# A change to a kernel

A Trainium2 kernel in raw Bass. Each change is traced through the code before it is run; then its result is given, and at the end why.

## The inputs

From the reference program:

~~~python
kernel_name = 'mk_adj_preln_d4_adj_r2_b240e2'
~~~

The reference program's inputs, by name, type and shape:

~~~text
x: float32 [8192, 128]
adj: int32 [8192, 8192]
L0_gnn_W: float32 [128, 128]
L0_gnn_a: float32 [256, 1]
L1_gnn_W: float32 [128, 128]
L1_gnn_a: float32 [256, 1]
L2_gnn_W: float32 [128, 128]
L2_gnn_a: float32 [1, 4, 64]
L3_gnn_W: float32 [128, 128]
L3_gnn_a: float32 [256, 1]
~~~

## The kernel

This version passes the check below. Parts that the changes do not touch are left out, as marked.

~~~python
from contextlib import ExitStack
import concourse.bass as bass
from concourse import mybir
ALU = mybir.AluOpType
ACT = mybir.ActivationFunctionType
AX = mybir.AxisListType
F32 = mybir.dt.float32
BF16 = mybir.dt.bfloat16
U8 = mybir.dt.uint8
U16 = mybir.dt.uint16
U32 = mybir.dt.uint32
I32 = mybir.dt.int32
P = 128
EPS = 1e-5
ALPHA = 0.2
THR = 1e-4
BIG = 2.0 ** 100
FLOOR = -2.0 ** 90
ROUND = 12582912.0
SLOTS = 16
HEADS = [1, 1, 4, 1]
SMALL = [2, 2, 1]
BIG_QUAD = len(SMALL)
BIG_SLOTS = [16, 9, 8, 8]
RING = [7, 6, 6, 5, 5, 5, 4, 4, 4]
FIRST_RING = BIG_QUAD + 1
LAST = [3, 3, 3]
FIRST_LAST = FIRST_RING + len(RING)
SLOTS_OF = SMALL + [BIG_SLOTS] + RING + LAST
QMAX = max(RING)
PAIR_RUNS = [(4, 7), (8, 5)]
AFTER_RUNS = 12
R_S, R_NL, R_ID, RW = 128, 132, 148, 152
T_T, T_AUX, T_S, TW = 128, 129, 132, 136
def slots_of(quad, j):
    return BIG_SLOTS[j] if quad == BIG_QUAD else SLOTS_OF[quad]
def score_slots(quad):
    if quad < BIG_QUAD:
        return max(SMALL)
    if quad == BIG_QUAD:
        return SLOTS
    return QMAX if quad < FIRST_LAST else max(LAST)
def gat_kernel(nc, x, adj, W0, a0, W1, a1, W2, a2, W3, a3, out):
    N, F = x.shape
    T = N // P
    QUADS = T // 4
    SMALL_TILES = 4 * BIG_QUAD
    SHIFT = P * SMALL_TILES
    HALF = N // 2
    HP = HALF // 2
    SEG = 512
    SEGS = HP // SEG
    CAND = 2 * SEGS * 8
    NC = SLOTS + 1
    NT = N + 1
    ODD0 = N + 1
    Ws, As = [W0, W1, W2, W3], [a0, a1, a2, a3]
    INST = [(l, h) for l in range(4) for h in range(HEADS[l])]
    rec_d = nc.dram_tensor("records_sorted", (N, RW), F32, kind="Internal").ap()
    tab_d = nc.dram_tensor("tables", (2 * NT, TW), F32, kind="Internal").ap()
    with ExitStack() as ctx:
        def sb(name, shape, dt):
            return ctx.enter_context(nc.sbuf_tensor(name, shape, dt))
        def sem(name):
            return ctx.enter_context(nc.semaphore(name))
        REC = sb("REC", [P, T, RW], F32)
        TBL = sb("TBL", [P, T, TW], F32)
        WA = sb("WA", [P, 4, TW], F32)
        WT = sb("WT", [P, P], F32)
        AV = sb("AV", [P, 4, 8], F32)
        IDN = sb("IDN", [P, P], F32)
        ONE = sb("ONE", [P, P], F32)
        ONEN = sb("ONEN", [P, P], F32)
        ZERO = sb("ZERO", [P, P], F32)
        MEAN = sb("MEAN", [P, F], F32)
        MEANR = sb("MEANR", [1, TW], F32)
        C100 = sb("C100", [P, 1], F32)
        ST = sb("ST", [P, 4, 6], F32)
        MV = sb("MV", [P, 4, 2], F32)
        NM = sb("NM", [P, 4], F32)
        VAR = sb("VAR", [P, T], F32)
        RSTD = sb("RSTD", [P, T], F32)
        NEWT = sb("NEWT", [P, T], F32)
        SEED = sb("SEED", [P, T], I32)
        HN = sb("HN", [P, 4, F], F32)
        HT = sb("HT", [P, 2, F], F32)
        NLU = sb("NLU", [P, T, SLOTS], U32)
        IDU = sb("IDU", [P, T], U32)
        DEGH = sb("DEGH", [P, 2 * T], F32)
        DEG = sb("DEG", [P, T], F32)
        RANKF = sb("RANKF", [P, T], F32)
        RANKU = sb("RANKU", [P, T], U32)
        FLAG = sb("FLAG", [P, 4], F32)
        FLAGI = sb("FLAGI", [P, 1], I32)
        AREA = sb("AREA", [P, 4, HALF], I32)
        AREB = sb("AREB", [P, 8192], F32)
        AREC = sb("AREC", [P, 3712], F32)
        area = AREA[:].rearrange("p a b -> p (a b)")
        def part(base, shape, dt=F32, of=None):
            n = 1
            for s in shape:
                n *= s
            of = area if of is None else of
            v = of[:, base:base + (n if dt in (F32, U32, I32) else n // 2)]
            if dt is not of.dtype:
                v = v.bitcast(dt)
            names = "abcd"[:len(shape)]
            if len(shape) == 1:
                return v
            return v.rearrange(f"p ({' '.join(names)}) -> p {' '.join(names)}",
                               **dict(zip(names, shape)))
        def part_c(base, shape, dt=F32):
            return part(base, shape, dt, AREC[:])
        mask = AREB[:, 0:2048].bitcast(U8).rearrange("p (b n) -> p b n", b=2)
        pair_code = AREB[:, 2048:4096].bitcast(U16)
        code = AREB[:, 4096:8192].rearrange("p (b n) -> p b n", b=2)
        CND = part_c(0, [2, CAND])
        CND2 = part_c(128, [CAND])
        TOP = part_c(192, [4, SLOTS])
        CQ = part_c(256, [4, SLOTS])
        D_R = part_c(320, [4, SLOTS])
        D_T = part_c(384, [4, SLOTS])
        D_ODD = part_c(448, [4, SLOTS])
        D_B = part_c(512, [4, SLOTS])
        D_W = part_c(576, [4, SLOTS])
        D_Q = part_c(640, [4, SLOTS])
# ... lines 127 to 129 left out
        UPPERF = part_c(1024, [P])
        CLS = part(0, [NC, T])
        OH = part(1152, [NC, T])
        OHB = part(2304, [NC, T], BF16)
        TOT = part(2944, [NC, T])
        SC = [part(4096, [NC, T]), part(5248, [NC, T])]
        CT = [part(6400, [NC + 1]), part(6432, [NC + 1])]
        UPPER = part(6464, [P], BF16)
        ONEB = part(6528, [P], BF16)
        CNT = part(6592, [T])
        MIS = part(6656, [T])
        VALID = part(6720, [T, SLOTS])
        DCAP = part(7744, [T])
        RING_BASE = 4 * SLOTS * TW
        G_BIG = part(0, [4, SLOTS, TW])
        G_LAST = [part(b * 4 * max(LAST) * TW, [4, max(LAST), TW]) for b in range(3)]
        G_RING = [part(RING_BASE + b * 4 * QMAX * TW, [4, QMAX, TW]) for b in range(2)]
        G_SMALL = [part(RING_BASE + 4 * QMAX * TW + b * 4 * max(SMALL) * TW, [4, max(SMALL), TW])
                   for b in range(3)]
        def kind_of(quad):
            if quad < BIG_QUAD:
                return quad, G_SMALL[quad]
            if quad == BIG_QUAD:
                return 3, G_BIG
            if quad < FIRST_LAST:
                return 4 + quad % 2, G_RING[quad % 2]
            return quad - FIRST_LAST, G_LAST[quad - FIRST_LAST]
        PR = AREB[:]
        VB = part_c(0, [T, SLOTS])
        SCO = part_c(1024, [4 * SLOTS * 4])
        PRB = part_c(1280, [4 * SLOTS * 4])
        AUX1 = part_c(1536, [4 * SLOTS])
        AUX2 = part_c(1600, [4 * SLOTS])
        MX = part_c(1664, [16])
        Z = part_c(1680, [16])
        RZ = part_c(1696, [16])
        LCNT = part_c(1712, [4])
        TOPA = part_c(1716, [4])
        HH = part_c(1728, [4, F])
        POS = part_c(2240, [4, F])
        NEG = part_c(2752, [4, F])
        EX = sb("EX", [P, 4, F], F32)
        X_ADJ = part(0, [N], I32)
        X_BIAS = part(0, [N])
        X_E = part(N, [N])
        X_T = AREB[:, 0:N]
        X_TC = part_c(0, [T])
        X_TG = part_c(64, [T])
        X_DIAG = part_c(128, [2, P])
        X_ST = part_c(384, [2, 4 * P])
        X_PT = part_c(1408, [2, 4 * P])
        X_M = part_c(2432, [8])
        X_H = part_c(2440, [F])
        X_E1 = part_c(2568, [F])
        def ps(name):
            return ctx.enter_context(nc.psum_tensor(name, [P, 512], F32))
# ... lines 186 to 210 left out
        raw_kept = sem("raw_kept")
        rstd_made = sem("rstd_made")
        tb_made = sem("tb_made")
        mean_made = sem("mean_made")
        meanrow_made = sem("meanrow_made")
# ... lines 216 to 251 left out
        def landed_by(quad):
            return sum(16 * slots_of(k, j) for k in range(quad + 1) if kind_of(k)[0] == kind_of(quad)[0]
                       for j in range(4))
        def landed_in_layer(quad):
            return landed_by(max(k for k in range(QUADS) if kind_of(k)[0] == kind_of(quad)[0]))
        TABLE_DMAS = 16 * (QUADS + 1)
        @block.sync
        def _(sp):
# ... lines 260 to 266 left out
            D = F // 4
# ... lines 268 to 272 left out
            def load_adj(t, h):
                sp.dma_start(AREA[:, h % 4, :], adj[bass.ds(t * P, P), (h % 2) * HALF:(h % 2 + 1) * HALF]
                             ).then_inc(adj_loaded[h % 4], 16)
# ... lines 276 to 281 left out
            def table_rows(l, t, n):
                return tab_d[bass.ds(l % 2 * NT + t * P, n * P), :].rearrange("(t p) w -> p t w", p=P)
            def store_mean(l):
                sp.wait_ge(meanrow_made, l + 1)
                sp.dma_start(tab_d[l % 2 * NT + N:l % 2 * NT + NT, :], MEANR[:]).then_inc(table_stored, 16)
            sp.wait_ge(rank_ready, 1)
            sp.dma_start(table_rows(0, 0, T), TBL[:]).then_inc(table_stored, 16)
            sp.dma_start(table_rows(1, 0, T), TBL[:]).then_inc(table_stored, 16)
            store_mean(0)
            sp.dma_start(tab_d[NT + N:2 * NT, :], MEANR[:]).then_inc(table_stored, 16)
            sp.wait_ge(flag_ready, 1)
            overflow = sp.value_load(FLAGI[0:1, 0:1])
            with sp.If(overflow == 0):
# ... lines 295 to 299 left out
                for l in range(1, 4):
                    with sp.Fori(0, QUADS) as q:
                        sp.wait_ge(tb_made, T * l + 4 * q + 4)
                        sp.dma_start(table_rows(l, 4 * q, 4), TBL[:, bass.ds(4 * q, 4), :]
                                     ).then_inc(table_stored, 16)
                    store_mean(l)
                sp.wait_ge(out_stored, 16 * T)
            with sp.Else():
                for inst in range(len(INST)):
                    with sp.Fori(0, T) as t:
                        sp.wait_ge(x_adj_free, inst * T + t + 1)
                        sp.dma_start(X_ADJ, adj[bass.ds(t * P, P), :]).then_inc(x_adj, 16)
                sp.wait_ge(x_out, 1)
                sp.dma_start(out.rearrange("(t p) f -> p t f", p=P), REC[:, :, 0:F]).then_inc(x_stored, 16)
# ... lines 314 to 316 left out
        def _(pool):
# ... lines 318 to 360 left out
            def gather_layer(l, last):
                pool.wait_ge(table_stored, TABLE_DMAS * l + 64)
                pool.nop(nofuse=True)
                for q in range(QUADS):
# ... lines 365 to 371 left out
                    for j in range(4):
                        for s in range(slots_of(q, j)):
                            t = 4 * q + j
                            pool.indirect_dma_start(
                                buffer[:, j, s, :], None, tab_d, bass.IndirectOffsetOnAxis(ap=NLU[:, t, s:s + 1], axis=0),
                                bounds_check=bound, oob_is_err=False,
                            ).then_inc(gathered[kind], 16)
                    if last and q >= 2:
                        scatter_quad(q - 2)
                if last:
                    scatter_quad(QUADS - 2)
                    scatter_quad(QUADS - 1)
            def scatter_quad(q):
                pool.wait_ge(x_final, q + 1)
                for j in range(4):
                    t = 4 * q + j
                    pool.indirect_dma_start(out, bass.IndirectOffsetOnAxis(ap=IDU[:, t:t + 1], axis=0),
                                            REC[:, t, 0:F], None, bounds_check=row_bound, oob_is_err=False,
                                            ).then_inc(out_stored, 16)
            pool.wait_ge(flag_ready, 1)
            overflow = pool.value_load(FLAGI[0:1, 0:1])
            with pool.If(overflow == 0):
                for t in range(T):
                    pool.indirect_dma_start(rec_d, bass.IndirectOffsetOnAxis(ap=RANKU[:, t:t + 1], axis=0),
                                            REC[:, t, :], None, bounds_check=row_bound, oob_is_err=False,
                                            ).then_inc(rec_scattered, 16)
                pool.wait_ge(lists_ready, 1)
                with pool.Fori(0, 3) as l:
                    gather_layer(l, False)
                gather_layer(3, True)
        @block.tensor
        def _(pe):
# ... lines 404 to 410 left out
            def project(l, no, j, kept):
                pe.wait_ge(hn_made, no + 1)
                nc.tensor.transpose(psT[j % 2][:, 0:P], HN[:, j, :], IDN[:]).then_inc(ht_psum, 1)
                pe.wait_ge(ht_made, no + 1)
                if kept is not None:
                    pe.wait_ge(*kept)
                nc.tensor.matmul(psW[j][:, 0:TW], HT[:, j % 2, :], WA[:, l, :], start=True, stop=True
                                 ).then_inc(wh_made, 1)
            def project_quad(l, q):
                no = T * l + 4 * q
                for j in range(5):
# ... lines 422 to 426 left out
                    if j >= 1:
                        pe.wait_ge(ht_made, no + j)
                        pe.wait_ge(tb_made, no)
                        nc.tensor.matmul(psW[j - 1][:, 0:TW], HT[:, (j - 1) % 2, :], WA[:, l, :],
                                         start=True, stop=True).then_inc(wh_made, 1)
            def average_quad(l, q):
                for j in range(4):
                    pe.wait_ge(tb_made, T * l + 4 * q + j + 1)
                    nc.tensor.matmul(psM[l % 2][:, 0:F], ONEN[:], TBL[:, 4 * q + j, 0:F],
                                     start=type(q) is int and q == 0 and j == 0,
                                     stop=type(q) is int and q == QUADS - 1 and j == 3,
                                     skip_group_check=True).then_inc(mean_made, 1)
            pe.wait_ge(consts, 1)
            for j in range(4):
                project(0, j, j, None)
            with pe.Fori(1, QUADS) as q:
                for j in range(4):
                    project(0, 4 * q + j, j, (raw_kept, 4 * q + j - 3))
# ... lines 445 to 456 left out
            average_quad(0, 0)
            with pe.Fori(1, QUADS - 1) as q:
                average_quad(0, q)
            average_quad(0, QUADS - 1)
# ... lines 461 to 464 left out
            with pe.If(overflow == 0):
                for l in range(1, 4):
                    project_quad(l, 0)
                    average_quad(l, 0)
                    with pe.Fori(1, QUADS - 1) as q:
                        project_quad(l, q)
                        average_quad(l, q)
                    project_quad(l, QUADS - 1)
                    average_quad(l, QUADS - 1)
            with pe.Else():
                pe.nop(nofuse=True).then_inc(x_tb, 1)
                pe.nop(nofuse=True).then_inc(x_tr, 1)
                for inst, (l, h) in enumerate(INST):
                    D = F // HEADS[l]
                    with pe.Fori(0, T // 2) as i:
                        for b in range(2):
                            n = inst * T + 2 * i + b
# ... lines 482 to 484 left out
                            pe.wait_ge(x_tbc, n + 1)
                    with pe.Fori(0, T) as t:
                        no = inst * T + t
                        pe.wait_ge(x_pr, no + 1)
                        nc.tensor.matmul(psM[1][:, 0:D], ZERO[:], ZERO[:, 0:D], start=True, stop=False,
                                         skip_group_check=True)
                        with pe.Fori(0, T // 8) as g:
                            for b in range(2):
                                pe.wait_ge(x_stg, no * (T // 4) + 2 * g + b + 1)
# ... lines 494 to 498 left out
                                for c in range(4):
                                    nc.tensor.matmul(psM[1][:, 0:D], X_PT[:, b, c * P:(c + 1) * P],
                                                     TBL[:, 8 * g + 4 * b + c, h * D:(h + 1) * D],
                                                     start=False, stop=False, skip_group_check=True)
                        nc.tensor.matmul(psM[1][:, 0:D], ZERO[:], ZERO[:, 0:D], start=False, stop=True,
                                         skip_group_check=True).then_inc(x_acc, 1)
                    if h == HEADS[l] - 1 and l < 3:
                        project_quad(l + 1, 0)
                        average_quad(l + 1, 0)
                        with pe.Fori(1, QUADS - 1) as q:
                            project_quad(l + 1, q)
                            average_quad(l + 1, q)
                        project_quad(l + 1, QUADS - 1)
                        average_quad(l + 1, QUADS - 1)
        @block.scalar
        def _(act):
            a = nc.scalar
            for l in range(4):
                act.wait_ge(wt_made, l + 1)
                a.activation(WT[:], psT[0][:, 0:P], ACT.Copy).then_inc(wt_copied, 1)
                act.wait_ge(wa_made, l + 1)
                a.activation(WA[:, l, F:TW], psW[0][:, 0:8], ACT.Copy).then_inc(wa_copied, 1)
            def centre(rows, moments, j):
                act.wait_ge(moments_made, moments)
                a.activation(HN[:, j, :], rows, ACT.Identity, bias=NM[:, j:j + 1]).then_inc(hn_made, 1)
            def rectify(no, j):
                act.wait_ge(ht_psum, no + 1)
                a.activation(HT[:, j % 2, :], psT[j % 2][:, 0:P], ACT.Relu).then_inc(ht_made, 1)
            def keep_raw(t, j):
                act.wait_ge(wh_made, t + 1)
                a.activation(TBL[:, t, :], psW[j][:, 0:TW], ACT.Copy).then_inc(raw_kept, 1)
            def centre_quad(l, q):
                for j in range(4):
                    centre(REC[:, 4 * q + j, 0:F], T + QUADS * l + q + 1, j)
            def rectify_quad(l, q, first=0, last=4):
                for j in range(first, last):
                    no = T * (l + 1) + 4 * q + j
                    if j >= 2:
                        act.wait_ge(wh_made, no - 1)
                    rectify(no, j)
            def keep_quad(l, q):
                act.wait_ge(rstd_made, 2 + QUADS * l + q)
                for j in range(4):
                    t = 4 * q + j
                    act.wait_ge(wh_made, T * (l + 1) + t + 1)
                    a.activation(TBL[:, t, :], psW[j][:, 0:TW], ACT.Copy, scale=RSTD[:, bass.ds(t, 1)]
                                 ).then_inc(tb_made, 1)
            act.wait_ge(consts, 1)
            def make_mask(i, h):
                act.wait_ge(adj_loaded[h % 4], 32 * i + 16 * (h // 4) + 16)
                if not (type(i) is int and h < 2):
                    act.wait_ge(mask_read, 8 * i + h - 1)
                a.activation(mask[:, h % 2, :], AREA[:, h % 4, :], ACT.Sigmoid, bias=C100[:], scale=200.0,
                             accum_out=DEGH[:, bass.ds(8 * i + h, 1)]).then_inc(mask_made, 1)
            def extract_quad(i):
                first = type(i) is int
                for j in range(4):
                    t = 4 * i + j
                    make_mask(i, 2 * j)
                    if not (first and j < 2):
                        keep_raw(t - 2, (j - 2) % 4)
                    if not (first and j < 1):
                        centre(REC[:, t - 1, 0:F], t, (j - 1) % 4)
                    make_mask(i, 2 * j + 1)
                    if not (first and j < 1):
                        rectify(t - 1, (j - 1) % 4)
            extract_quad(0)
            with act.Fori(1, QUADS) as i:
                extract_quad(i)
            keep_raw(T - 2, 2)
            centre(REC[:, T - 1, 0:F], T, 3)
            rectify(T - 1, 3)
            keep_raw(T - 1, 3)
            act.drain()
            act.wait_ge(rstd_made, 1)
            with act.Fori(0, T) as t:
                a.activation(TBL[:, t, :], TBL[:, t, :], ACT.Copy, scale=RSTD[:, bass.ds(t, 1)]).then_inc(tb_made, 1)
            def exp_scores(l, q, k):
                n = 4 * k * HEADS[l]
                act.wait_ge(sc_made, QUADS * l + q + 1)
                a.activation(PRB[:, 0:n], SCO[:, 0:n], ACT.Exp).then_inc(exp_made, 1)
            def exp_negative(l, q):
                act.wait_ge(h_made, QUADS * l + q + 1)
                a.activation(NEG, HH, ACT.Relu, scale=-1.0)
                act.drain()
                a.activation(EX[:], NEG, ACT.Exp, scale=-1.0).then_inc(ex_made, 1)
            act.wait_ge(flag_ready, 1)
            overflow = act.value_load(FLAGI[0:1, 0:1])
            with act.If(overflow == 0):
                for l in range(4):
                    def quad(q):
                        exp_negative(l, q)
                        if l < 3:
                            centre_quad(l, q)
                            rectify_quad(l, q, 0, 2)
                        if type(q) is not int:
                            exp_scores(l, q + 1, QMAX)
                        elif q < QUADS - 1:
                            exp_scores(l, q + 1, score_slots(q + 1))
                        if l < 3:
                            rectify_quad(l, q, 2, 4)
                            keep_quad(l, q)
                    exp_scores(l, 0, score_slots(0))
                    for q in range(FIRST_RING):
                        quad(q)
                    with act.Fori(FIRST_RING, AFTER_RUNS) as q:
                        quad(q)
                    for q in range(AFTER_RUNS, QUADS):
                        quad(q)
            with act.Else():
                for inst, (l, h) in enumerate(INST):
                    D = F // HEADS[l]
                    with act.Fori(0, T // 2) as i:
                        for b in range(2):
                            act.wait_ge(x_tb, inst * T + 2 * i + b + 2)
                            nc.scalar.activation(X_T[:, bass.ds(i * (2 * P) + b * P, P)], psX[b][:, 0:P], ACT.Copy
                                                 ).then_inc(x_tbc, 1)
                    with act.Fori(0, T) as t:
                        no = inst * T + t
                        act.wait_ge(x_sc, no + 1)
                        nc.scalar.activation(X_E, X_E, ACT.Exp, bias=X_M[:, 1:2], accum_out=X_M[:, 2:3]
                                             ).then_inc(x_exp, 1)
                        with act.Fori(0, T // 8) as g:
                            for b in range(2):
                                act.wait_ge(x_tr, no * (T // 4) + 2 * g + b + 2)
                                nc.scalar.activation(X_PT[:, b, :], psX[b][:], ACT.Copy).then_inc(x_trc, 1)
                        act.wait_ge(x_en, no + 1)
                        nc.scalar.activation(X_E1[:, 0:D], X_H[:, 0:D], ACT.Exp).then_inc(x_ex, 1)
                    if h == HEADS[l] - 1 and l < 3:
                        with act.Fori(0, QUADS) as q:
                            centre_quad(l, q)
                            rectify_quad(l, q)
                            keep_quad(l, q)
        def moments(dve, v, q):
            for j in range(4):
                v.bn_stats(ST[:, j, :], REC[:, 4 * q + j, 0:F])
            dve.drain()
            for j in range(4):
                v.bn_aggr(MV[:, j, :], ST[:, j, :])
            dve.drain()
            v.tensor_scalar(NM[:], MV[:, :, 0], -1.0, None, ALU.mult).then_inc(moments_made, 1)
            v.tensor_scalar(VAR[:, bass.ds(4 * q, 4)], MV[:, :, 1], EPS, None, ALU.add)
        def seed_bits(v, t, n, step):
            at = bass.ds(t, n)
            if step == 0:
                v.tensor_scalar(SEED[:, 0:n], VAR[:, at].bitcast(I32), 1, None, ALU.arith_shift_right)
            else:
                v.tensor_scalar(RSTD[:, at].bitcast(I32), SEED[:, 0:n], -1.0, float(0x5F3759DF),
                                ALU.mult, ALU.add)
        def newton(v, t, n, step):
            at = bass.ds(t, n)
            y, u = RSTD[:, at], NEWT[:, 0:n]
            if step == 0:
                return v.tensor_tensor(u, y, y, ALU.mult)
            if step == 1:
                return v.scalar_tensor_tensor(u, u, -0.5, VAR[:, at], ALU.mult, ALU.mult)
            return v.scalar_tensor_tensor(y, u, 1.5, y, ALU.add, ALU.mult)
        def deviations(dve, v, t, n):
            dve.drain()
            for step in range(2):
                seed_bits(v, t, n, step)
                dve.drain()
            for step in range(9):
                last = newton(v, t, n, step % 3)
                if step < 8:
                    dve.drain()
            last.then_inc(rstd_made, 1)
        def fast(dve, v):
            v.memset(area[:, 0:RING_BASE + 8 * QMAX * TW].bitcast(F32), 0.0)
            def read_lists(t, n):
                at = bass.ds(t, n)
                NL = REC[:, at, R_NL:R_NL + SLOTS]
                pads = PRV(n)
# ... lines 672 to 680 left out
            def PRV(n):
                return PR[:, 0:n * SLOTS].rearrange("p (t s) -> p t s", s=SLOTS)
            dve.wait_ge(rec_loaded, 16)
            read_lists(0, SMALL_TILES)
# ... lines 685 to 688 left out
            for l in range(4):
# ... lines 690 to 692 left out
                def quad(q, sample, slots, run):
                    attend(dve, v, l, q, sample, slots)
                    update(dve, v, l, q)
                    if sample < QUADS - 1:
                        scores(dve, v, l, q + 1, sample + 1, run)
                for q in range(FIRST_RING):
                    quad(q, q, max(BIG_SLOTS) if q == BIG_QUAD else slots_of(q, 0), None)
                for first, slots in PAIR_RUNS:
                    with dve.Fori(first, first + 4, 2) as q:
                        for b in range(2):
                            quad(q + b, first + b, slots, first + b + 1)
                for q in range(AFTER_RUNS, QUADS):
                    quad(q, q, slots_of(q, 0), None)
                if l < 3:
                    deviations(dve, v, T - 4, 4)
        def mean_row(dve, v, l):
            dve.wait_ge(mean_made, T * (l + 1))
            v.tensor_copy(MEANR[:, 0:F], psM[l % 2][0:1, 0:F])
            v.memset(MEANR[:, T_AUX:T_AUX + 1], 0.0).then_inc(meanrow_made, 1)
        def scores(dve, v, l, q, sample, run=None):
            H = HEADS[l]
            k = score_slots(sample)
            n = 4 * k * H
            kind, g = kind_of(sample)
            tiles = bass.ds(4 * q, 4)
            sco = SCO[:, 0:n].rearrange("p (j s h) -> p j s h", j=4, h=H)
            per_slot = lambda ap: ap.unsqueeze(2).to_broadcast([P, 4, k, H])
            heads = lambda ap: ap[:, 0:4 * H].rearrange("p (j h) -> p j h", j=4)
            aux1 = AUX1[:, 0:4 * k].rearrange("p (j s) -> p j s", j=4)
            at = None if sample == 0 or l == 3 else 4 * q - 4
            src = REC[:, tiles, R_S:R_S + H] if l == 0 else TBL[:, tiles, T_S:T_S + H]
            if l > 0 and sample == 0:
                dve.wait_ge(tb_made, T * (l + 1))
            if run is None:
                dve.wait_ge(gathered[kind], l * landed_in_layer(q) + landed_by(q))
            else:
                step = (landed_by(run + 2) - landed_by(run)) // 2
                dve.wait_ge(gathered[kind], q * step + (l * landed_in_layer(run) + landed_by(run) - step * run))
            v.tensor_tensor(sco, g[:, :, 0:k, T_T:T_T + H], per_slot(src), ALU.add)
            if l == 1:
                v.tensor_scalar(aux1, g[:, :, 0:k, T_AUX], 0.0, 1.0, ALU.not_equal, ALU.subtract)
            if at is not None:
                seed_bits(v, at, 4, 0)
            dve.drain()
            v.scalar_tensor_tensor(SCO[:, 0:n], SCO[:, 0:n], ALPHA, SCO[:, 0:n], ALU.mult, ALU.max)
            if l == 1:
                v.scalar_tensor_tensor(aux1, aux1, BIG, VB[:, tiles, 0:k], ALU.mult, ALU.add)
            if at is not None:
                seed_bits(v, at, 4, 1)
            dve.drain()
            if l == 1:
# ... lines 744 to 760 left out
            if at is not None:
                last = newton(v, at, 4, 2)
                for step in range(3, 9):
                    dve.drain()
                    last = newton(v, at, 4, step % 3)
                last.then_inc(rstd_made, 1)
        def attend(dve, v, l, q, sample, k):
            H = HEADS[l]
# ... lines 769 to 810 left out
            if l == 1:
                dve.drain()
                summed = v.tensor_tensor(HH, HH, TBL[:, tiles, 0:F], ALU.add)
            summed.then_inc(h_made, 1)
        def update(dve, v, l, q):
            rows = REC[:, bass.ds(4 * q, 4), 0:F]
            dve.drain()
            v.scalar_tensor_tensor(POS, HH, 0.0, rows, ALU.max, ALU.add)
# ... lines 819 to 827 left out
        def dense(dve, v):
            for inst, (l, h) in enumerate(INST):
                D = F // HEADS[l]
                if h == 0:
                    dve.wait_ge(mean_made, T * (l + 1))
                    v.tensor_copy(MEAN[:], psM[l % 2][:, 0:F])
                v.tensor_copy(X_TC, TBL[:, :, T_T + h])
                if l == 1:
                    v.tensor_scalar(X_TG, TBL[:, :, T_AUX], 0.0, 1.0, ALU.not_equal, ALU.subtract)
                    dve.drain()
                    v.scalar_tensor_tensor(X_TC, X_TG, BIG, X_TC, ALU.mult, ALU.add)
                dve.drain()
                with dve.Fori(0, T // 2) as i:
                    for b in range(2):
                        dve.wait_ge(x_tb, inst * T + 2 * i + b + 1)
                        v.tensor_scalar(X_DIAG[:, b, :], IDN[:], X_TC[:, bass.ds(2 * i + b, 1)], None, ALU.mult
                                        ).then_inc(x_diag, 1)
                dve.wait_ge(x_tbc, (inst + 1) * T)
                with dve.Fori(0, T) as t:
                    no = inst * T + t
                    v.memset(X_M[:, 3:4], 0.0).then_inc(x_adj_free, 1)
                    dve.wait_ge(x_adj, 16 * no + 16)
                    v.tensor_scalar(X_BIAS, X_ADJ, 0.0, 1.0, ALU.is_gt, ALU.subtract)
                    v.tensor_scalar(X_E, X_T, TBL[:, t, T_S + h:T_S + h + 1], None, ALU.add)
                    dve.drain()
                    v.scalar_tensor_tensor(X_E, X_E, ALPHA, X_E, ALU.mult, ALU.max)
# ... lines 854 to 869 left out
                    if l == 1:
# ... lines 871 to 876 left out
                        dve.drain()
                        v.tensor_copy(X_H[:, 0:D], TBL[:, t, 0:D]).then_inc(x_pr, 1)
                    else:
                        v.tensor_scalar(X_H[:, 0:D], MEAN[:, h * D:(h + 1) * D], X_M[:, 6:7], None, ALU.mult
                                        ).then_inc(x_pr, 1)
                    dve.drain()
                    with dve.Fori(0, T // 8) as g:
                        for b in range(2):
                            dve.wait_ge(x_tr, no * (T // 4) + 2 * g + b + 1)
                            v.tensor_copy(X_ST[:, b, :], X_E[:, bass.ds(g * (8 * P) + b * (4 * P), 4 * P)]
                                          ).then_inc(x_stg, 1)
                    dve.wait_ge(x_acc, no + 1)
# ... lines 889 to 896 left out
                    dve.drain()
                if h == HEADS[l] - 1 and l < 3:
                    with dve.Fori(0, QUADS) as q:
                        dve.wait_ge(hn_made, T * (l + 1) + 4 * q)
                        moments(dve, v, q)
                        deviations(dve, v, 4 * q, 4)
            v.memset(X_M[:, 0:1], 0.0).then_inc(x_out, 1)
        @block.vector
        def _(dve):
            v = nc.vector
            v.memset(AV[:], 0.0)
            dve.drain()
            v.memset(AV[:, 1, 1:2], 1.0).then_inc(av_set, 1)
            v.memset(ONEN[:], 1.0 / N)
            v.memset(ZERO[:], 0.0)
            v.memset(MEANR[:], 0.0)
            v.memset(C100[:], -100.0).then_inc(consts, 1)
            dve.wait_ge(x_loaded, 16)
            dve.wait_ge(iotas, 5)
            v.tensor_copy(REC[:, :, R_ID], RANKU[:])
            v.memset(REC[:, :, R_ID + 1:RW], 0.0).then_inc(lists_free, 1)
            def codes_of(i, j, half):
                dve.wait_ge(mask_made, 8 * i + 2 * j + half + 1)
                v.tensor_tensor(code[:, half, :], mask[:, half, :].bitcast(U16),
                                pair_code[:, half * HP:(half + 1) * HP], ALU.mult).then_inc(mask_read, 1)
            def candidates(j, half):
                for s in range(SEGS):
                    at = (half * SEGS + s) * 8
                    v.max(CND[:, j % 2, at:at + 8], code[:, half, s * SEG:(s + 1) * SEG])
            def hand_codes(j, first):
                op = v.tensor_copy(CQ[:, j, :], TOP[:, j, :])
                if j == 3:
                    op.then_inc(codes_ready, 1)
            def lists_largest(n):
                dve.wait_ge(decoded, n)
                dve.nop(nofuse=True)
                for j in range(4):
                    v.max(S16[:, j, 0:8], L32[:, j, :])
            def lists_replace():
                for j in range(4):
                    op = v.match_replace(S32[:, j, :], S16[:, j, 0:8], L32[:, j, :], 0.0)
                op.then_inc(lists_free, 1)
            def lists_next():
                for j in range(4):
                    v.max(S16[:, j, 8:16], S32[:, j, :])
            def extract_quad(i):
                first = type(i) is int
                for j in range(4):
                    t = 4 * i + j
                    p1, p2 = (j - 1) % 4, (j - 2) % 4
                    codes_of(i, j, 0)
                    v.bn_stats(ST[:, j, :], REC[:, t, 0:F])
                    dve.drain()
                    candidates(j, 0)
                    if not (first and j < 1):
                        v.max(TOP[:, p1, 0:8], CND[:, p1 % 2, :])
                    if not (first and j < 2):
                        v.max(TOP[:, p2, 8:16], CND2)
                    v.bn_aggr(MV[:, j, :], ST[:, j, :])
                    if not first and j == 3:
                        lists_replace()
                    codes_of(i, j, 1)
                    dve.drain()
                    candidates(j, 1)
                    if not (first and j < 1):
                        v.match_replace(CND2, TOP[:, p1, 0:8], CND[:, p1 % 2, :], 0.0)
                    v.tensor_scalar(NM[:, j:j + 1], MV[:, j, 0:1], -1.0, None, ALU.mult).then_inc(moments_made, 1)
                    v.tensor_scalar(VAR[:, bass.ds(t, 1)], MV[:, j, 1:2], EPS, None, ALU.add)
                    if not first and j == 2:
                        dve.wait_ge(codes_taken, i)
                    if not (first and j < 2):
                        hand_codes(p2, first)
                    if not first and j == 2:
                        lists_largest(i)
                    if not first and j == 3:
                        lists_next()
                        dve.drain()
                        v.tensor_copy(REC[:, bass.ds(4 * i - 4, 4), R_NL:R_NL + SLOTS], S16)
            extract_quad(0)
            with dve.Fori(1, QUADS) as i:
                extract_quad(i)
            dve.drain()
            v.max(TOP[:, 3, 0:8], CND[:, 1, :])
            v.max(TOP[:, 2, 8:16], CND2)
            dve.drain()
            v.match_replace(CND2, TOP[:, 3, 0:8], CND[:, 1, :], 0.0)
            hand_codes(2, False)
            dve.drain()
            v.max(TOP[:, 3, 8:16], CND2)
            dve.drain()
            hand_codes(3, False)
            deviations(dve, v, 0, T)
            v.tensor_tensor(DEG[:], DEGH[:, 0:2 * T:2], DEGH[:, 1:2 * T:2], ALU.add)
            for k in range(NC):
                v.memset(CLS[:, k, :], float(SLOTS - k))
            v.memset(ONEB, 1.0)
            dve.wait_ge(upper_made, 1)
            v.tensor_copy(UPPER, UPPERF)
            dve.drain()
            v.tensor_scalar(DEG[:], DEG[:], ROUND, None, ALU.add)
            dve.drain()
            v.tensor_scalar(DEG[:], DEG[:], ROUND, None, ALU.subtract)
            dve.drain()
            v.tensor_scalar(DCAP, DEG[:], float(SLOTS), None, ALU.min)
            dve.drain()
            v.tensor_tensor(OHB, CLS, DCAP.unsqueeze(1).to_broadcast([P, NC, T]), ALU.is_equal
                            ).then_inc(onehot_made, 1)
            lists_largest(QUADS)
            dve.drain()
            lists_replace()
            dve.drain()
            lists_next()
            dve.drain()
            v.tensor_copy(REC[:, T - 4:T, R_NL:R_NL + SLOTS], S16)
            dve.drain()
            v.tensor_scalar(VALID, REC[:, :, R_NL:R_NL + SLOTS], 0.0, None, ALU.is_gt)
            def bank(i):
                return i * 512, min(512, NC * T - i * 512)
            tot = TOT.rearrange("p c t -> p (c t)")
            dve.wait_ge(prefix_made, 3)
            for i, src in enumerate((psX[0], psX[1], psW[1])):
                at, w = bank(i)
                v.tensor_copy(tot[:, at:at + w], src[:, 0:w])
            dve.drain()
            v.tensor_reduce(CNT, VALID, AX.X, ALU.add)
            src, step, n = TOT, 1, 0
            while step < T:
                dst = SC[n % 2]
                v.tensor_tensor(dst[:, :, step:], src[:, :, step:], src[:, :, :T - step], ALU.add)
                v.tensor_copy(dst[:, :, 0:step], src[:, :, 0:step])
                dve.drain()
                if n == 0:
                    v.tensor_tensor(MIS, CNT, DEG[:], ALU.not_equal)
                if n == 1:
                    v.tensor_reduce(FLAG[:, 0:1], MIS, AX.X, ALU.add)
                src, step, n = dst, 2 * step, n + 1
            run_t, other = src, SC[n % 2]
            v.memset(CT[0][:, 0:1], 0.0)
            v.tensor_copy(CT[0][:, 1:NC + 1], run_t[:, :, T - 1])
            v.tensor_tensor(other, run_t, TOT, ALU.subtract)
            dve.drain()
            m, step = 0, 1
            while step < NC + 1:
                v.tensor_tensor(CT[1 - m][:, step:], CT[m][:, step:], CT[m][:, :NC + 1 - step], ALU.add)
                v.tensor_copy(CT[1 - m][:, 0:step], CT[m][:, 0:step])
                dve.drain()
                m, step = 1 - m, 2 * step
            above = CT[m]
            v.tensor_tensor(other, other, above[:, 0:NC].unsqueeze(2).to_broadcast([P, NC, T]), ALU.add)
# ... lines 1046 to 1070 left out
            v.tensor_copy(FLAG[:, 1:2], FLAG[:, 0:1]).then_inc(miss_made, 1)
            dve.wait_ge(tb_made, T)
            v.tensor_scalar(TBL[:, :, T_AUX], RANKF[:], float(NT), None, ALU.add)
            v.tensor_copy(REC[:, :, R_S:R_S + 4], TBL[:, :, T_S:T_S + 4]).then_inc(rank_ready, 1)
            dve.wait_ge(flag_summed, 1)
            v.tensor_copy(FLAGI[:], psM[1][:, 0:1]).then_inc(flag_ready, 1)
# ... lines 1077 to 1084 left out
_INS = ["x", "adj", "L0_gnn_W", "L0_gnn_a", "L1_gnn_W", "L1_gnn_a", "L2_gnn_W", "L2_gnn_a",
        "L3_gnn_W", "L3_gnn_a"]
_OUTS = [((8192, 128), "float32")]
def kernel(**inputs):
# ... lines 1089 to 1094 left out
    for name in _INS:
        a = _np.ascontiguousarray(inputs[name])
        arrays[f"in_{name}_dram"] = a
        args.append(nc.dram_tensor(f"in_{name}_dram", a.shape, _mybir.dt.from_np(a.dtype), kind="ExternalInput").ap())
    for i, (shape, dtype) in enumerate(_OUTS):
        dt = _mybir.dt.from_np(_np.dtype(dtype))
        args.append(nc.dram_tensor(f"out_{i}_dram", shape, dt, kind="ExternalOutput").ap())
    gat_kernel(nc, *args)
    r = _run(nc, [arrays], core_ids=[0])
    return r.results[0]["out_0_dram"]
~~~

## The check

Each version is built for the chip and then run in the instruction-level simulator with its race detector on. The run must end, and the outputs must be finite and agree with the reference within bounds. A version can fail by a data race, a semaphore race, a deadlock, NaN or inf, wrong values, a read of memory that it has not written, or a refusal by the build. The simulator fills memory that was never written with NaN and refuses most reads of bytes that still belong to an earlier tile. The race detector takes semaphore waits and drains, with what follows from them, as order. Queue order serves between TensorE's matmuls and transposes, except in the row-tile case below; on another engine it does not order a compute instruction's write after an earlier compute instruction's read, whatever the distance. It also counts as data races, when nothing orders them, two engines on one PSUM bank and 32-partition quadrant, reads included; two matmuls from different row tiles of one tiling mode into one bank and quadrant; and two Pool instructions in which different Q7 cores both read or both write the same 16 partitions, the cores being counted from each operand's start partition. A wait on an engine's compute instruction covers its earlier compute instructions. Most reads of SBUF or PSUM bytes last written under another tensor's name are refused, padding included.

## Change 1, to the kernel above

~~~diff
--- before.py
+++ after.py
@@ -80,8 +80,8 @@
         NM = sb("NM", [P, 4], F32)
         VAR = sb("VAR", [P, T], F32)
         RSTD = sb("RSTD", [P, T], F32)
-        NEWT = sb("NEWT", [P, T], F32)
-        SEED = sb("SEED", [P, T], I32)
+        NEWT = sb("NEWT", [P, 4], F32)
+        SEED = sb("SEED", [P, 4], I32)
         HN = sb("HN", [P, 4, F], F32)
         HT = sb("HT", [P, 2, F], F32)
         NLU = sb("NLU", [P, T, SLOTS], U32)
@@ -537,7 +537,7 @@
                         act.wait_ge(wh_made, no - 1)
                     rectify(no, j)
             def keep_quad(l, q):
-                act.wait_ge(rstd_made, 2 + QUADS * l + q)
+                act.wait_ge(rstd_made, QUADS + QUADS * l + q + 1)
                 for j in range(4):
                     t = 4 * q + j
                     act.wait_ge(wh_made, T * (l + 1) + t + 1)
@@ -546,12 +546,16 @@
             act.wait_ge(consts, 1)
             def make_mask(i, h):
                 act.wait_ge(adj_loaded[h % 4], 32 * i + 16 * (h // 4) + 16)
-                if not (type(i) is int and h < 2):
+                if not (type(i) is int and i == 0 and h < 2):
                     act.wait_ge(mask_read, 8 * i + h - 1)
                 a.activation(mask[:, h % 2, :], AREA[:, h % 4, :], ACT.Sigmoid, bias=C100[:], scale=200.0,
                              accum_out=DEGH[:, bass.ds(8 * i + h, 1)]).then_inc(mask_made, 1)
+            def scale(t, rstds):
+                act.wait_ge(rstd_made, rstds)
+                act.drain()
+                a.activation(TBL[:, t, :], TBL[:, t, :], ACT.Copy, scale=RSTD[:, bass.ds(t, 1)]).then_inc(tb_made, 1)
             def extract_quad(i):
-                first = type(i) is int
+                first = type(i) is int and i == 0
                 for j in range(4):
                     t = 4 * i + j
                     make_mask(i, 2 * j)
@@ -562,17 +566,18 @@
                     make_mask(i, 2 * j + 1)
                     if not (first and j < 1):
                         rectify(t - 1, (j - 1) % 4)
+                    if type(i) is not int:
+                        scale(t - 8, i - 1)
             extract_quad(0)
-            with act.Fori(1, QUADS) as i:
+            extract_quad(1)
+            with act.Fori(2, QUADS) as i:
                 extract_quad(i)
             keep_raw(T - 2, 2)
             centre(REC[:, T - 1, 0:F], T, 3)
             rectify(T - 1, 3)
             keep_raw(T - 1, 3)
-            act.drain()
-            act.wait_ge(rstd_made, 1)
-            with act.Fori(0, T) as t:
-                a.activation(TBL[:, t, :], TBL[:, t, :], ACT.Copy, scale=RSTD[:, bass.ds(t, 1)]).then_inc(tb_made, 1)
+            for t in range(T - 8, T):
+                scale(t, t // 4 + 1)
             def exp_scores(l, q, k):
                 n = 4 * k * HEADS[l]
                 act.wait_ge(sc_made, QUADS * l + q + 1)
@@ -941,11 +946,17 @@
                     v.max(S16[:, j, 8:16], S32[:, j, :])
             def extract_quad(i):
                 first = type(i) is int
+                def deviation_step(step):
+                    if step < 2:
+                        return seed_bits(v, 4 * i - 4, 4, step)
+                    return newton(v, 4 * i - 4, 4, (step - 2) % 3)
                 for j in range(4):
                     t = 4 * i + j
                     p1, p2 = (j - 1) % 4, (j - 2) % 4
                     codes_of(i, j, 0)
                     v.bn_stats(ST[:, j, :], REC[:, t, 0:F])
+                    if not first:
+                        deviation_step(2 * j)
                     dve.drain()
                     candidates(j, 0)
                     if not (first and j < 1):
@@ -956,6 +967,8 @@
                     if not first and j == 3:
                         lists_replace()
                     codes_of(i, j, 1)
+                    if not first:
+                        deviation_step(2 * j + 1)
                     dve.drain()
                     candidates(j, 1)
                     if not (first and j < 1):
@@ -970,7 +983,10 @@
                         lists_largest(i)
                     if not first and j == 3:
                         lists_next()
-                        dve.drain()
+                        for step in range(8, 11):
+                            deviation = deviation_step(step)
+                            dve.drain()
+                        deviation.then_inc(rstd_made, 1)
                         v.tensor_copy(REC[:, bass.ds(4 * i - 4, 4), R_NL:R_NL + SLOTS], S16)
             extract_quad(0)
             with dve.Fori(1, QUADS) as i:
@@ -985,7 +1001,7 @@
             v.max(TOP[:, 3, 8:16], CND2)
             dve.drain()
             hand_codes(3, False)
-            deviations(dve, v, 0, T)
+            deviations(dve, v, T - 4, 4)
             v.tensor_tensor(DEG[:], DEGH[:, 0:2 * T:2], DEGH[:, 1:2 * T:2], ALU.add)
             for k in range(NC):
                 v.memset(CLS[:, k, :], float(SLOTS - k))
~~~

### Trace

1. Hunks in order.
   - NEWT and SEED shrink from [P, T] to [P, 4].
   - `keep_quad` waits for `QUADS + QUADS*l + q + 1` on `rstd_made`.
   - `make_mask` and the ACT `extract_quad` now treat only `i == 0` as first. A new `scale(t, rstds)` waits, drains and scales TBL[:, t, :] in place, with an increment of `tb_made`.
   - ACT peels trip 1, loops over 2..15 with `scale(t - 8, i - 1)`, and ends with eight static scales.
   - DVE gains `deviation_step`: steps 0..7 run in the half-tiles and 8..10 at the end of a quad, with one `rstd_made` increment per quad.
   - The tail call becomes `deviations(dve, v, T - 4, 4)`.

2. Shapes. N = 8192, so T = 64 and QUADS = 16. The remaining users of NEWT and SEED are `deviations(dve, v, T - 4, 4)` twice, `deviations(dve, v, 4 * q, 4)` in `dense`, `scores` with n = 4, and `deviation_step` with n = 4. `SEED[:, 0:n]` and `NEWT[:, 0:n]` stay within four columns. SBUF use shrinks.

3. Count of `rstd_made`. The DVE loop over i = 1..15 gives 15 and the tail gives 16. Layer l then adds 16 per layer: `scores` for q+1 gives 15 and the closing `deviations` gives one. For l = 0, q = 0 the wait is 17, which is the first deviation of layer 0. For l = 2, q = 15 it is 16+32+16 = 64, and the total is 16+48 = 64. In `dense` each quad increments once, so the same numbers hold. All increments come from DVE in order, so no other engine can meet a wait.

4. Does `scale` wait for the right quad? In ACT trip i, tile t-8 = 4(i-2)+j belongs to quad i-2. DVE handles that quad in its trip i-1 (`4 * i - 4` with i-1 gives 4(i-2)), and its increment brings the count to i-1.
   - Trip 2: tiles 0..3, wait 1.
   - Trip 8: tiles 24..27, wait 7.
   - Trip 15: tiles 52..55, wait 14.
   - Tail: tiles 56..59 wait 15, tiles 60..63 wait 16.
   Every tile is scaled once and `tb_made` ends at 64 = T, in tile order. `average_quad` waits `4q+j+1` on it, which stays correct.

5. Is the raw row present before it is scaled? `keep_raw(t - 2, ...)` writes tile 4i+j-2 in trip i, so tile t-8 was kept well before. In the tail, tile 63 is kept by `keep_raw(T - 1, 3)`, and `act.drain()` in each `scale` orders the write before the read. No PE or DVE read of TBL precedes its `tb_made` wait in the printed lines.

6. Could the new wait close a cycle? ACT trip i blocks on DVE finishing trip i-1. That trip needs `mask_made` up to 8(i-1)+8 = 8i, already incremented by ACT, plus `codes_taken` and `decoded`, which Pool supplies from codes DVE handed over earlier. The decode lines are left out. `make_mask(i, 1)` already waits for `mask_read` 8i, that is, for every code of trip i-1. The remainder of DVE's trip asks for no later ACT work. In the tail, DVE's last deviations need the last masks, which ACT made before the static scales. No cycle appears.

7. Peeled ACT trip 1. `make_mask(1, 0)` waits `mask_read` 7 and `make_mask(1, 1)` waits 8. Buffer h % 2 was last used by mask number 8i+h-2, so its read brings the count to 8i+h-1. That is exact. `first` is False at i = 1, so `keep_raw(2, 2)`, `centre(REC[:, 3, ...], 4, 3)` and `rectify(3, 3)` run as the old loop ran them. No scale is issued, as `type(i) is not int` is false.

8. DVE steps. In each tile, step 2j precedes the first drain and step 2j+1 precedes the second, so consecutive steps have a drain between them. Steps 0 and 1 are the seed; steps 2..10 map through `(step - 2) % 3` to three full Newton rounds, the same nine as in `deviations`. Step 7 is followed by the drain of j = 3; steps 8, 9 and 10 have drains after them. The three drains also stand between `lists_next` and the copy of S16, replacing the removed drain. SEED, NEWT and RSTD overwrites in the next trip follow drains too.

9. `deviation.then_inc(rstd_made, 1)` is called after the drain was issued, but on the handle of the step-10 instruction. The increment therefore rides on the write of RSTD, which is what ACT must see. `deviations` likewise attaches to a kept handle, `last`, though with nothing issued after it.

10. Does step 0 see VAR? For i >= 2, VAR[4i-1] was written in the previous j = 3, and the drains at the end of that trip follow. For i = 1 the writer is in the static `extract_quad(0)`: the VAR[3] write, then `hand_codes(1, True)`, then the next trip's `codes_of`, `bn_stats` and seed step 0, with no drain. The `mask_made` wait of 9 does not cover it: ACT's ninth mask waits only for `mask_read` 7, before that write.

11. Is this read-after-write a fault? The Trainium skill (VectorE page, the DRAIN section) says a same-engine read directly behind the write is stale, and that one intervening DVE op removes it. Here three datapath operations intervene, two of them streaming 2048 and 128 elements, and the write is one column. The check's stated strictness irrespective of distance concerns a write after an earlier read, which this is not. The printed passing code has a similar shape: `moments` ends with the VAR write, and `scores` issues a large `tensor_tensor` before `seed_bits`, though the end of `update` is left out, so a drain may be hidden there. The value will be right; only a detector demanding a drain for distant reads after writes would object.

12. Write-after-read on RSTD: layer 0 `scores` rewrites it after `dve.wait_ge(tb_made, T)`, which covers all of ACT's scale reads. VAR of a quad is not rewritten in extraction. `scalar_tensor_tensor` operands all start at partition 0 in SBUF, so they are legal.

13. Weighing. Counts, tile coverage and the drains agree. The riskiest new access is the seed read of VAR[:, 3] on trip 1, separated by `hand_codes`, `codes_of` and `bn_stats` rather than a drain. The forecast is a pass, with a data race as the remaining possibility.

Verdict before the run: it passes the check (chance of passing: 73 in 100).

### Result

The version failed with a data race.

~~~text
RaceCondition: Single-core race (core 0)
READ(VAR) without proper synchronization with prior op WRITE(VAR) which is DVE instruction #73, but this READ is only synchronized with DVE instructions through #66.
Prior Instruction I-5681 : DVE TensorScalarPtr out=[dt.float32@VAR_set+3:[[64, 128], [1, 1]]] in=[dt.float32@MV_set+7:[[8, 128], [1, 1]], 0.00001] op0=AluOpType.add reverse0=False op1=AluOpType.bypass reverse1=False apply_transpose=False is_tensor_scalar_addr=False is_scalar_tensor_tensor=False is_tensor_tensor_scan=False negate_second_output=False 
Current Instruction I-5703 : DVE TensorScalarPtr out=[dt.int32@SEED_set:[[4, 128], [1, 4]]] in=[dt.int32@VAR_set:R[DVE_tmp_5708][[64, 128], [1, 4]], 1] op0=AluOpType.arith_shift_right reverse0=False op1=AluOpType.bypass reverse1=False apply_transpose=False is_tensor_scalar_addr=False is_scalar_tensor_tensor=False is_tensor_tensor_scan=False negate_second_output=False 
~~~

## Trying a fix

Step 10 found it. Instruction #73 is the static `extract_quad(0)` writing `VAR_set+3`; I-5703 is trip 1's `deviation_step(0)`, reading four VAR columns into SEED while synchronized only through #66. A drain must stand between them; one before the DVE loop supplies it once.

~~~diff
--- before.py
+++ after.py
@@ -990,4 +990,5 @@
                         v.tensor_copy(REC[:, bass.ds(4 * i - 4, 4), R_NL:R_NL + SLOTS], S16)
             extract_quad(0)
+            dve.drain()
             with dve.Fori(1, QUADS) as i:
                 extract_quad(i)
~~~

The drain covers the VAR[:, 3] write before trip 1 reads it. Later trips already have the three drains of steps 8 to 10 between the last VAR write and the next seed read, and `deviations` starts with a drain. The patch adds no semaphore increment and no memory, so every count stays. What remains is a fault hidden behind this first message, in the ACT scaling or in left-out lines; the recounted waits make that less likely. Chance of passing: 88 in 100.

The patched version passed the check.

The run confirms that the drain before DVE's loop orders the seed read and that the check finds no second fault behind it; the patched version was not run on a chip. The patch cures the fault and keeps the whole change. "A drain must stand between them" is too strict: a covering wait would also serve.

## Why change 1 failed

The deciding rule is in the check's text: order comes from waits and drains, and queue order serves only TensorE. A DVE read after a DVE write therefore needs one of them, whatever stands between.

Before the change, every VAR read of this phase came after the extraction loop, in `deviations(dve, v, 0, T)`, which begins with `dve.drain()`.

On a chip, harm is unlikely. The Trainium skill's VectorE page measured that one intervening DVE op removes the stale read, and three stand here. It reports that for its own cases; this pair on a chip was not run.

The trace in hindsight. Step 11 went wrong. Step 10 had found the exact pair, with "no drain" between and the `mask_made` wait correctly excluded. Step 11 then closed it with "The check's stated strictness irrespective of distance concerns a write after an earlier read, which this is not."

That took one explicit clause as the limit of the rule. The page's "one intervening DVE op" is a measurement on silicon; it does not decide what this detector takes as order.

Step 11 also leaned on `moments` followed by `scores` as a similar shape, while conceding that a drain may be hidden there; that supports nothing. Step 13 repeated the conclusion by counting `hand_codes`, `codes_of` and `bn_stats` as separation.

The counts in steps 3, 4, 6, 7 and 8 hold on recounting.

To carry over. When a computation is spread through a software-pipelined DVE loop, check its reads in the first looped trip against the writes of the peeled trip, the last one above all, and require a drain or a covering wait between them. Intervening instructions may spare the chip but do not satisfy this race detector.
